# A change to a kernel

A Trainium2 kernel in raw Bass. Each change is traced through the code before it is run; then its result is given, and at the end why.

## The inputs

The reference program's inputs, by name, type and shape:

~~~text
x: float32 [16, 112, 256]
ctx_1024: float32 [16, 375, 256]
L0_xattn_Wq: float32 [256, 256]
L0_xattn_bq: float32 [256]
L0_xattn_Wk: float32 [256, 256]
L0_xattn_bk: float32 [256]
L0_xattn_Wv: float32 [256, 256]
L0_xattn_bv: float32 [256]
L0_xattn_Wo: float32 [256, 256]
L0_xattn_bo: float32 [256]
L0_ffn_classifier_weight: float32 [40, 256]
L0_ffn_e_score_correction_bias: float32 [40]
L0_ffn_gate_up_proj: float32 [40, 256, 256]
L0_ffn_down_proj: float32 [32, 256, 128]
L1_xattn_Wq: float32 [256, 256]
L1_xattn_bq: float32 [256]
L1_xattn_Wk: float32 [256, 256]
L1_xattn_bk: float32 [256]
L1_xattn_Wv: float32 [256, 256]
L1_xattn_bv: float32 [256]
L1_xattn_Wp: float32 [256, 256]
L1_xattn_bp: float32 [256]
L1_ffn_w_gate: float32 [704, 256]
L1_ffn_w_up: float32 [704, 256]
L1_ffn_w_down: float32 [256, 704]
~~~

## The kernel

This version passes the check below. Parts that the changes do not touch are left out, as marked.

~~~python
import numpy as np
import concourse.bass as bass
from concourse import mybir
from contextlib import ExitStack
F32 = mybir.dt.float32
F16 = mybir.dt.float16
U32 = mybir.dt.uint32
ALU = mybir.AluOpType
ACT = mybir.ActivationFunctionType
AX_X = mybir.AxisListType.X
B, S, D = 16, 112, 256
M = 375
KC = 125
NJ = M // KC
H, HD = 16, 16
C2 = D // 128
PAIRS = H // 2
GT, GI = 4, 4
ER, EZ, TOPK, EI = 32, 8, 6, 128
ET = ER + EZ
# ... lines 21 to 23 left out
CT = CB * S
FI = 704
FCH = [128] * 5 + [64]
# ... lines 27 to 32 stand in the diff
NW16 = 3 * 6 * D // 16 // B
EPS = 1e-5
PRED = 1.0 - 2.0 ** -22
# ... lines 36 to 42 left out
class Chain:
    def __init__(self, eng, sem):
        self.eng, self.sem, self.base, self.i, self.per, self.k = eng, sem, 0, None, 0, 0
# ... lines 46 to 51 left out
    def link(self, ins):
        ins.then_inc(self.sem, 1)
        self.k += 1
        if self.i is None:
            self.base += 1
            self.k = 0
            self.eng.wait_ge(self.sem, self.base)
        else:
            self.eng.wait_ge(self.sem, self.i * self.per + (self.base + self.k))
class Tally:
# ... lines 62 to 66 left out
    def step(self, n=1):
        self.eng.reg_add(self.reg, self.reg, n)
def build(nc, x, ctxT, attn, wc, ebias, powers, wgu, wdn, fg, fu, fd, out):
    ctx = ExitStack()
    with ctx:
        def sb(name, shape, dt=F32):
            return ctx.enter_context(nc.sbuf_tensor(name, shape, dt))
        def sem(name):
            return ctx.enter_context(nc.semaphore(name))
        kscr = nc.dram_tensor("kscr", (B, C2, 128, 2, M), F16, kind="Internal").ap()
        qscr = nc.dram_tensor("qscr", (B, C2, 128, 2, S), F16, kind="Internal").ap()
        X = sb("X", [S, B * D])
        ident = sb("ident", [128, 128])
        ident16 = sb("ident16", [128, 128], F16)
        wq = [sb(f"wq{l}", [128, C2, D]) for l in (0, 1)]
# ... lines 82 to 84 left out
        bqk = [sb(f"bqk{l}", [128, 2 * C2]) for l in (0, 1)]
        bv_sb = [sb(f"bv{l}", [128, C2]) for l in (0, 1)]
        bo_sb = [sb(f"bo{l}", [128, D]) for l in (0, 1)]
        ctx_sb = [sb(f"ctx{p}", [128, C2, M]) for p in (0, 1)]
# ... lines 89 to 91 left out
        mv = sb("mv", [128, 2 * B])
        var, nt, rstd = (sb(n, [128, B]) for n in ("var", "nt", "rstd"))
        xn = [sb(f"xn{p}", [128, D]) for p in (0, 1)]
        xT = [sb(f"xT{p}", [128, C2, S]) for p in (0, 1)]
        ksp = [sb(f"ksp{p}", [128, C2, 2, M], F16) for p in (0, 1)]
        qsp = [sb(f"qsp{p}", [128, C2, 2, S], F16) for p in (0, 1)]
        Kp = sb("Kp", [128, NR * PAIRS * M], F16)
        Qz = sb("Qz", [128, NR * PAIRS * 2 * S], F16)
# ... lines 100 to 109 left out
        xT2 = sb("xT2", [128, C2, B * S])
        wc_sb = sb("wc_sb", [128, C2, ET])
        eb_sb = sb("eb_sb", [128, ET])
        W = sb("W", [128, B * ET])
# ... lines 114 to 130 left out
        spare = Pr[0][:, :, :, :].rearrange("r j h q -> r (j h q)")
        probs, biased, gt, eq, cu, c2 = (spare[0:S, B * ET * n:B * ET * (n + 1)].rearrange("q (b e) -> q b e", e=ET)
                                         for n in range(6))
        spare1 = Pr[1][:, :, :, :].rearrange("r j h q -> r (j h q)")
        hfirst, hrest = ([spare1[:, CT * (2 * n + p):CT * (2 * n + p + 1)] for p in (0, 1)] for n in (0, 1))
        sg, hf, qh = (spare1[:, FI * n:FI * (n + 1)] for n in range(3))
        xq = spare1[:, 3 * FI:3 * FI + D]
        xqT = spare1[:, 3 * FI + D:3 * FI + D + C2 * S].rearrange("p (c q) -> p c q", c=C2)
        hT = spare1[:, 3 * FI + D + C2 * S:3 * FI + D + (C2 + 6) * S].rearrange("p (c q) -> p c q", c=6)
        kfull = [spare1[:, CH * CT + C2 * M * n:CH * CT + C2 * M * (n + 1)].rearrange("p (c m) -> p c m", c=C2)
                 for n in (0, 1)]
        at = 3 * FI + D + (C2 + 6) * S
        qrh, qch = (spare1[:, at + FI * n:at + FI * (n + 1)] for n in range(2))
        at += 2 * FI
# ... lines 145 to 150 stand in the diff
        LG0, LGW = 2 * 512, 64
        first_weights_loaded = sem("first_weights_loaded")
        x_loaded = sem("x_loaded")
# ... lines 154 to 162 left out
        x_normalised = sem("x_normalised")
        x_is_turned = sem("x_is_turned")
        xT_copied = sem("xT_copied")
        keys_projected = sem("keys_projected")
        queries_projected = sem("queries_projected")
        keys_high_ready = sem("keys_high_ready")
        keys_low_ready = sem("keys_low_ready")
        queries_high_ready = sem("queries_high_ready")
        queries_low_ready = sem("queries_low_ready")
        split_stored = [sem(f"split_stored{p}") for p in (0, 1)]
        kq_loaded = [sem(f"kq_loaded{r}") for r in range(NR)]
        values_ctx_loaded = [sem(f"values_ctx_loaded{p}") for p in (0, 1)]
# ... lines 175 to 182 left out
        col_scores_ready = sem("col_scores_ready")
# ... lines 184 to 186 left out
        out_projected = sem("out_projected")
        residual_added = sem("residual_added")
        sums_copied = sem("sums_copied")
# ... lines 190 to 195 stand in the diff
        logits_ready = sem("logits_ready")
        logits_shifted = sem("logits_shifted")
        tokens_routed = sem("tokens_routed")
# ... lines 199 to 245 left out
        def qslot(s):
            return (0, 1, 0)[s]
# ... lines 248 to 252 left out
        def _(sp):
            for par in (0, 1):
                sp.sem_inc(split_stored[par], 16)
            def load_ctx(b, par):
                sp.dma_start(ctx_sb[par][:, :, :].rearrange("p c m -> p (c m)"),
                             ctxT[bass.ds(b, 1)].rearrange("b p n -> p (b n)")).then_inc(ctx_loaded[par], 16)
            def weight(dst, src, done):
                sp.dma_start(dst[:, :, :], src.rearrange("(c p) o -> p c o", p=128)).then_inc(done, 16)
# ... lines 261 to 264 left out
            sp.dma_start(bqk[0][:, :], attn[0]["bqk"]).then_inc(first_weights_loaded, 16)
            load_ctx(1, 1)
            for l in (0, 1):
                a = attn[l]
                if l == 1:
                    weight(wq[1], a["wq"], weights_loaded)
                    weight(wk[1], a["wk"], weights_loaded)
                    sp.dma_start(bqk[1][:, :], a["bqk"]).then_inc(weights_loaded, 16)
# ... lines 273 to 285 left out
            def store_keys(b, n, par):
                for ready in (keys_high_ready, keys_low_ready):
                    sp.wait_ge(ready, n)
                sp.dma_start(kscr[bass.ds(b, 1)].rearrange("b c p s m -> p (b c) (s m)"),
                             ksp[par][:, :, :, :].rearrange("p c s m -> p c (s m)")).then_inc(split_stored[par], 16)
            def store_queries(b, n, par):
                for ready in (queries_high_ready, queries_low_ready):
                    sp.wait_ge(ready, n)
                sp.dma_start(qscr[bass.ds(b, 1)].rearrange("b c p s m -> p (b c) (s m)"),
                             qsp[par][:, :, :, :].rearrange("p c s m -> p c (s m)")).then_inc(split_stored[par], 16)
            for l in (0, 1):
# ... lines 297 to 313 stand in the diff
                    for part in (0, 1):
# ... lines 315 to 324 stand in the diff
                    load_ctx(2, 0)
                    with sp.Fori(0, B // 2 - 2) as i:
                        for par in (0, 1):
                            sp.wait_ge(keys_projected, i * 2 + (par + 3))
                            load_ctx(i * 2 + (par + 3), 1 - par)
                            store_keys(i * 2 + par, i * 2 + (par + 2), par)
                            store_queries(i * 2 + par, i * 2 + (par + 2), par)
                    sp.wait_ge(keys_projected, B - 1)
                    load_ctx(B - 1, 1)
                    sp.wait_ge(padding_set, 7)
                    for b in range(B - 4, B):
                        store_keys(b, b + 2, b % 2)
# ... lines 337 to 353 stand in the diff
                        sp.wait_ge(values_projected, 2 * (B * l + b + 1))
                        load_values_ctx(b + 2, b % 2)
# ... lines 356 to 362 stand in the diff
                        sp.dma_start(wgu_sb[e % NE][:, :, :], wgu[e].rearrange("(c p) o -> p c o", p=128)).then_inc(
                            gate_up_weights_loaded[e % NE], 16)
                        sp.dma_start(wdn_sb[e % NE][:, :], wdn[e]).then_inc(down_weights_loaded[e % NE], 16)
# ... lines 366 to 370 left out
                    sp.wait_ge(keys_projected, B + 2)
                    load_ctx(2, 0)
                    with sp.Fori(0, B // 2 - 2) as i:
                        for par in (0, 1):
                            sp.wait_ge(keys_projected, i * 2 + (B + par + 3))
                            load_ctx(i * 2 + (par + 3), 1 - par)
                            store_keys(i * 2 + par, i * 2 + (B + par + 2), par)
                    sp.wait_ge(keys_projected, 2 * B - 1)
# ... lines 379 to 384 stand in the diff
            with sp.Fori(0, B) as i:
                sp.wait_ge(ffn_added, i + 1)
# ... lines 387 to 389 left out
        def _(pool):
            nc.gpsimd.memset(onecol[:, :], 1.0).then_inc(constants_set, 1)
            nc.gpsimd.memset(warm[:, :], 0.0).then_inc(constants_set, 1)
            nc.gpsimd.memset(ident[:, :], 0.0).then_inc(ident_ready, 1)
# ... lines 394 to 400 left out
            nc.gpsimd.memset(Qz[:, :], 0.0).then_inc(padding_set, 1)
# ... lines 402 to 404 left out
            nc.gpsimd.memset(fq[64:128, 5 * D:6 * D], 0.0).then_inc(padding_set, 1)
            nc.gpsimd.memset(fq[64:128, 11 * D:12 * D], 0.0).then_inc(padding_set, 1)
# ... lines 407 to 413 stand in the diff
            pool.wait_ge(weights_loaded, NW)
            add_bias(0)
            def quantise_weights(b):
# ... lines 417 to 423 left out
                P.tensor_tensor(blocks(qrw), blocks(w0), spread(rcw[b % 2]), ALU.mult).then_inc(pool_link, 1)
                pool.wait_ge(pool_link, 7 * b + 1)
                P.tensor_tensor(qcw, qrw, qrw, ALU.mult).then_inc(pool_link, 1)
                pool.wait_ge(pool_link, 7 * b + 2)
                P.tensor_scalar(qtw, qcw, 4.0, 1.0, ALU.is_ge, ALU.add)
                P.tensor_scalar(qcw, qcw, 16.0, 1.0, ALU.is_ge, ALU.add).then_inc(pool_link, 1)
                pool.wait_ge(pool_link, 7 * b + 3)
                P.tensor_tensor(qcw, qcw, qtw, ALU.mult).then_inc(pool_link, 1)
                pool.wait_ge(pool_link, 7 * b + 4)
                P.tensor_scalar(qrw, qrw, PRED, None, ALU.mult)
                P.tensor_scalar(qcw, qcw, MAGIC, None, ALU.mult).then_inc(pool_link, 1)
                pool.wait_ge(pool_link, 7 * b + 5)
                P.tensor_tensor(qrw, qrw, qcw, ALU.add).then_inc(pool_link, 1)
                pool.wait_ge(pool_link, 7 * b + 6)
                P.tensor_tensor(qrw, qrw, qcw, ALU.subtract).then_inc(pool_link, 1)
                pool.wait_ge(pool_link, 7 * b + 7)
                P.tensor_tensor(blocks(w0), blocks(qrw), spread(scw[b % 2]), ALU.mult).then_inc(weights_quantised, 1)
            for b in range(B):
                quantise_weights(b)
            with pool.Fori(0, B // 2) as i:
                for par in (0, 1):
                    pool.wait_ge(keys_high_ready, i * 2 + (B + par + 2))
                    nc.gpsimd.tensor_tensor(ksp[par][:, :, 1, :], kfull[par], ksp[par][:, :, 0, :],
                                            ALU.subtract).then_inc(keys_low_ready, 1)
            add_bias(1)
            G = nc.gpsimd
            def over(dst, src, factor, nb, done):
                blk = lambda t: t[0:S, 0:16 * nb].rearrange("p (b e) -> p b e", e=16)
                G.tensor_tensor(blk(dst), blk(src), factor[0:S, :].rearrange("p (b o) -> p b o", o=1).broadcast_to(
                    [S, nb, 16]), ALU.mult).then_inc(done, 1)
# ... lines 454 to 489 left out
        def _(pe):
            mm = nc.tensor.matmul
            pe.wait_ge(ident_ready, 4)
            pe.sem_inc(keys_projected, 1)
# ... lines 494 to 496 left out
            def project_keys(l, g, par, nctx):
                pe.wait_ge(ctx_loaded[par], nctx)
                wait_from(pe, keys_low_ready if l == 0 else keys_high_ready, g)
# ... lines 500 to 503 left out
                last.then_inc(keys_projected, 1)
            for l in (0, 1):
                g0 = B * l
# ... lines 507 to 510 left out
                def turn_x(g, par):
                    pe.wait_ge(x_normalised, g + 1)
                    for c in range(C2):
                        last = nc.tensor.transpose(ps[:, 6 + par, c * S:(c + 1) * S],
                                                   xn[par][0:S, 128 * c:128 * c + 128], ident[0:S, 0:S])
                    last.then_inc(x_is_turned, 1)
                def project_queries(g, par):
                    pe.wait_ge(xT_copied, g + 1)
                    if not (isinstance(g, int) and g == 0):
                        pe.wait_ge(queries_low_ready, g)
                    for m in range(C2):
                        for c in range(C2):
                            last = mm(ps[:, 4 + par, m * S:(m + 1) * S], wq[l][:, c, 128 * m:128 * m + 128],
                                      xT[par][:, c, :], start=(c == 0), stop=(c == C2 - 1))
# ... lines 525 to 551 stand in the diff
                    if p == 1 and g > 0:
                        pe.wait_ge(maxima_copied, g)
                    k0, q0 = (g % NR * PAIRS + p) * M, (g % NR * PAIRS + p) * 2 * S
                    for u in (0, 1):
                        last = mm(ps[0:S, 2 * (p % 2) + u, 0:M], Qz[0:96, q0 + u * S:q0 + (u + 1) * S],
                                  Kp[0:96, k0:k0 + M], start=True, stop=True)
                    last.then_inc(row_scores_ready, 1)
                def score_cols(g, k):
                    t, j = divmod(k, NJ)
                    if k == 0:
                        pe.wait_ge(maxima_flattened, 32 * (g + 1))
                    if g * NJ * GT + k >= 2:
                        pe.wait_ge(exps_ready, g * NJ * GT + k - 1)
                    for u in (0, 1):
                        p = 2 * t + u
                        k0, q0 = (g % NR * PAIRS + p) * M + j * KC, (g % NR * PAIRS + p) * 2 * S
                        last = mm(ps[0:KC, 4 + k % 2, u * 2 * S:(u + 1) * 2 * S],
                                  Kp[0:98, k0:k0 + KC], Qz[0:98, q0:q0 + 2 * S], start=True, stop=True)
                    last.then_inc(col_scores_ready, 1)
                def sum_values(g, t):
# ... lines 572 to 575 left out
                    for j in range(NJ):
                        pe.wait_ge(exps_ready, g * NJ * GT + NJ * t + j + 1)
# ... lines 578 to 604 left out
                def project_values(g, j, c):
                    if j == 0 and c == 0:
                        pe.wait_ge(values_ctx_loaded[g % 2], 16 * (B // 2 * l + (g - g0) // 2 + 1))
# ... lines 608 to 610 left out
                    last = mm(ps[0:KC, 7, (j % 2) * D:(j % 2 + 1) * D],
                              ctx_sb[g % 2][:, c, j * KC:(j + 1) * KC], wv[l][:, c, :],
# ... lines 613 to 615 left out
                def project_out(g):
                    pe.wait_ge(values_biased, g + 1)
                    for c in range(C2):
# ... lines 619 to 636 stand in the diff
                        elif step == "M" and b < B - 1:
                            turn_maxima(g + 1)
                        elif step == "C":
                            score_cols(g, next(cols))
                        elif step == "A":
                            sum_values(g, next(sums))
                        elif step == "S" and b > 0:
                            turn_sums(g - 1)
                        elif step == "T" and b > 0:
# ... lines 646 to 653 left out
                if l == 0:
# ... lines 655 to 687 left out
                    mm(ps[0:1, 2, 0:ER], onecol[0:S, :], used[0:S, :], start=True, stop=True).then_inc(used_by_chunks, 1)
# ... lines 689 to 697 left out
                    def gate_up(e, c, bank, done):
# ... lines 699 to 703 left out
                        last.then_inc(done, 1)
                    def down(e, h, bank, done):
# ... lines 706 to 708 left out
                        last.then_inc(done, 1)
# ... lines 710 to 730 left out
                    pe.wait_ge(keys_high_ready, 2 * B + 1)
# ... lines 732 to 762 left out
            def gate_or_up(w, bank, done):
# ... lines 764 to 768 left out
                last.then_inc(done, 1)
# ... lines 770 to 807 left out
        def _(act):
            A = nc.scalar.activation
            def keys_high(l, g, i, par):
                act.wait_ge(keys_projected, g + 2)
                act.wait_ge(split_stored[par], i * (32 - 16 * l) + (32 * (B // 2 * l) + 16))
                if l == 1:
                    act.wait_ge(keys_low_ready, g)
                    for m in range(C2):
                        A(kfull[par][:, m, :], ps[:, 4 + 2 * par + m, 0:M], ACT.Identity, bias=bqk[1][:, 2 + m:3 + m])
                for m in range(C2):
                    last = A(ksp[par][:, m, 0, :], ps[:, 4 * l + 2 * par + m, 0:M], ACT.Identity,
                             bias=bqk[l][:, 2 + m:3 + m])
                last.then_inc(keys_high_ready, 1)
            for l in (0, 1):
                g0 = B * l
# ... lines 823 to 825 left out
                    act.wait_ge(experts_done, 1)
                def x_turned(g, par):
                    act.wait_ge(x_is_turned, g + 2)
# ... lines 829 to 859 stand in the diff
                    act.wait_ge(col_scores_ready, g * NJ * GT + k + 1)
                    A(Pr[g % 2][0:KC, j, GI * t:GI * t + GI, :].rearrange("r h q -> r (h q)"),
                      ps[0:KC, 4 + k % 2, 0:GI * S], ACT.Exp, scale=scale).then_inc(exps_ready, 1)
                def values_out(g):
                    act.wait_ge(values_projected, 2 * g + 1)
                    A(Vx[g % 2][0:KC, 0:2, :, 0:HD],
                      ps[0:KC, 7, :].rearrange("r (j h d) -> r j h d", j=2, d=HD), ACT.Copy).then_inc(values_copied, 1)
                def last_values_out(g):
                    act.wait_ge(values_projected, 2 * g + 2)
                    A(Vx[g % 2][0:KC, 2, :, 0:HD], ps[0:KC, 7, 0:D].rearrange("r (h d) -> r h d", d=HD),
                      ACT.Copy).then_inc(values_copied, 1)
# ... lines 871 to 875 left out
                def sums_out(g):
                    act.wait_ge(values_summed, g + 1)
                    A(Ot[:, :, :].rearrange("r t q -> r (t q)"), ps[:, 6, 0:GT * S], ACT.Copy).then_inc(sums_copied, 1)
# ... lines 879 to 894 left out
                if l == 0:
# ... lines 896 to 898 left out
                    with act.Fori(0, B // 2) as i:
                        for par in (0, 1):
# ... lines 901 to 903 left out
                            A(xT[par][:, :, :].rearrange("p c q -> p (c q)"), ps[:, par, 0:C2 * S], ACT.Copy).then_inc(router_xT_copied, 1)
# ... lines 905 to 908 left out
                    A(probs, probs, ACT.Exp).then_inc(router_exps_ready, 1)
# ... lines 910 to 917 left out
                    A(warm[:, :], warm[:, :], ACT.Silu).then_inc(silu_table_loaded, 1)
                    act.wait_ge(silu_table_loaded, 1)
                    def first_silu(e):
                        if e < ER:
                            act.wait_ge(first_gate_up_ready, e + 1)
                            A(hfirst[e % 2], ps[:, e % 2, 0:CT], ACT.Silu).then_inc(first_silu_ready, 1)
                    def rest_silu(c):
                        rest_n.step()
                        act.wait_ge(rest_gate_up_ready, rest_n.now())
                        A(hrest[c % 2], ps[:, 2 + c % 2, 0:CT], ACT.Silu).then_inc(rest_silu_ready, 1)
# ... lines 928 to 933 left out
            for k, (w, pieces) in enumerate(TURNS):
                act.wait_ge(weights_turned, k + 1)
                a, c, _ = pieces[0]
                if w < 2:
                    n = sum(FCH[a] for a, _, _ in pieces)
                    A((fgT, fuT)[w][:, c, 128 * a:128 * a + n], ps[:, k % 2, 0:n], ACT.Copy).then_inc(weights_copied, 1)
                else:
                    n, r = len(pieces) // 2, FCH[c]
                    A(fdT[0:r, c:c + n, :], ps[0:r, k % 2, 0:256 * n].rearrange("r (c o) -> r c o", o=D),
                      ACT.Copy).then_inc(weights_copied, 1)
            def xq_turned(i):
                act.wait_ge(xq_is_turned, i + 1)
                A(xqT[:, :, :].rearrange("p c q -> p (c q)"), ps[:, 4, 0:C2 * S], ACT.Copy).then_inc(xqT_copied, 1)
            def gate(i):
                act.wait_ge(ffn_gate_ready, i + 1)
                A(sg[0:S, :].rearrange("p (a b) -> p a b", a=2), ps[0:S, 0:2, 0:FI // 2], ACT.Silu).then_inc(ffn_silu_ready, 1)
            def h_turned(i):
                act.wait_ge(hq_is_turned, i + 1)
                A(hT[:, 0:3, :].rearrange("p c q -> p (c q)"), ps[:, 5, 0:3 * S], ACT.Copy).then_inc(hqT_copied, 1)
                A(hT[:, 3:5, :].rearrange("p c q -> p (c q)"), ps[:, 6, 0:2 * S], ACT.Copy).then_inc(hqT_copied, 1)
                A(hT[0:64, 5, :], ps[0:64, 6, 2 * S:3 * S], ACT.Copy).then_inc(hqT_copied, 1)
# ... lines 955 to 967 left out
        def _(dve):
            V = nc.vector
# ... lines 970 to 992 stand in the diff
            def scale_weights(b, k):
                w0 = fq[:, 16 * NW16 * b:16 * NW16 * (b + 1)]
                if k == 0:
                    ch.link(V.tensor_reduce(amw[:, :], w0.rearrange("p (b e) -> p b e", e=16), AX_X, ALU.max,
                                            apply_absolute_value=True))
                elif k == 1:
                    if b >= 2:
                        dve.wait_ge(weights_quantised, b - 1)
                    ch.link(V.tensor_scalar(scw[b % 2][:, :], amw[:, :], 1.0 / 6.0, 1e-12, ALU.mult, ALU.max))
                else:
                    V.reciprocal(rcw[b % 2][:, :], scw[b % 2][:, :]).then_inc(weight_scales_ready, 1)
            def fp4_step(p, r, c, n, k):
                if k == 0:
                    return V.tensor_scalar(c[0:p, 0:n].bitcast(U32), r[0:p, 0:n].bitcast(U32), 0x7F800000, None,
                                           ALU.bitwise_and)
                if k == 1:
                    return V.tensor_scalar(c[0:p, 0:n], c[0:p, 0:n], 1.0, MAGIC, ALU.max, ALU.mult)
                if k == 2:
                    return V.scalar_tensor_tensor(r[0:p, 0:n], r[0:p, 0:n], PRED, c[0:p, 0:n], ALU.mult, ALU.add)
                return V.tensor_tensor(r[0:p, 0:n], r[0:p, 0:n], c[0:p, 0:n], ALU.subtract)
# ... lines 1013 to 1049 stand in the diff
                    dve.wait_ge(row_scores_ready, g * PAIRS + p + 1)
                    V.tensor_reduce(ext[0:S, 2 * p:2 * p + 2], ps[0:S, 2 * (p % 2):2 * (p % 2) + 2, 0:M],
                                    AX_X, red).then_inc(row_maximum_taken, 1)
                def split_maxima(g):
                    dve.wait_ge(row_maximum_taken, (g + 1) * PAIRS)
                    ch.link(V.tensor_scalar(mm16[0:S, 0:H], ext[0:S, :], -1.0, None, ALU.mult))
                    V.scalar_tensor_tensor(mm16[0:S, H:2 * H], ext[0:S, :], -1.0, mm16[0:S, 0:H],
                                           ALU.mult, ALU.subtract).then_inc(maxima_split, 1)
                def copy_maxima(g):
                    dve.wait_ge(maxima_turned, g + 1)
                    if g > 0:
                        dve.wait_ge(maxima_flattened, 32 * g)
                    V.tensor_copy(mT[0:2 * H, :], ps[0:2 * H, 3, 400:400 + S // 2].bitcast(F16)).then_inc(maxima_copied, 1)
                def normalise(g):
# ... lines 1064 to 1066 left out
                    V.tensor_tensor(Oq[0:S, :].rearrange("q (h d) -> q h d", d=HD), sums[:, :, 0:HD],
                                    den[0:S, :].rearrange("q (h o) -> q h o", o=1).broadcast_to([S, H, HD]),
                                    ALU.mult).then_inc(values_normalised, 1)
                def residual(g, b):
# ... lines 1071 to 1073 left out
                    V.tensor_tensor(xb, xb, ps[0:S, 7, 0:D], ALU.add).then_inc(residual_added, 1)
                    dve.wait_ge(residual_added, g + 1)
                    V.bn_stats(stats[0:S, b * 6:b * 6 + 6], xb).then_inc(stats_ready, 1)
# ... lines 1077 to 1086 stand in the diff
                        if step == "max" and b < B - 1:
                            row_maximum(g + 1, next(pairs))
                        elif step == "split" and b < B - 1:
                            split_maxima(g + 1)
                        elif step == "copy" and b < B - 1:
                            copy_maxima(g + 1)
                        elif step == "normalise" and b > 0:
# ... lines 1094 to 1100 left out
                dve.wait_ge(stats_ready, g0 + B)
                if l == 0:
                    norms(True)
                    with dve.Fori(0, B // 2) as i:
                        for par in (0, 1):
                            dve.wait_ge(router_x_turned, i * 2 + (par + 1))
                            layer_norm(i * 2 + par, xn[par]).then_inc(router_x_normalised, 1)
# ... lines 1108 to 1111 left out
                    V.tensor_tensor(probs, lg, spread(top[0:S, :]), ALU.subtract).then_inc(logits_shifted, 1)
# ... lines 1113 to 1125 left out
                    src, step = eq, 1
                    while step < ET:
# ... lines 1128 to 1130 left out
                        src, step = dst, 2 * step
# ... lines 1132 to 1136 left out
                    V.scalar_tensor_tensor(w3, probs, ESCALE, gt, ALU.mult, ALU.mult).then_inc(tokens_routed, 1)
# ... lines 1138 to 1152 left out
                    def gate(h, bank, done):
                        V.tensor_tensor(h, h, ps[:, bank, CT:2 * CT], ALU.mult).then_inc(done, 1)
                    def add(e, c, bank, done):
# ... lines 1156 to 1160 left out
                        last.then_inc(done, 1)
# ... lines 1162 to 1214 left out
            def x_scales(i, par):
                ch.link(layer_norm(i, xn[0]))
                scales(S, xn[0], amx, scx[par], rcx, NX).then_inc(x_scales_ready, 1)
# ... lines 1218 to 1220 left out
            def gate_h(i, par):
                dve.wait_ge(ffn_silu_ready, i + 1)
                dve.wait_ge(ffn_up_ready, i + 1)
                V.tensor_tensor(hf[0:S, :].rearrange("p (a b) -> p a b", a=2),
                                sg[0:S, :].rearrange("p (a b) -> p a b", a=2), ps[0:S, 2:4, 0:FI // 2],
                                ALU.mult).then_inc(h_gated, 1)
# ... lines 1227 to 1260 left out
def kernel(**inputs):
# ... lines 1262 to 1265 left out
    def give(name, a):
        a = np.ascontiguousarray(a)
        arrays[name] = a
        return nc.dram_tensor(name, a.shape, mybir.dt.from_np(a.dtype), kind="ExternalInput").ap()
# ... lines 1270 to 1273 left out
    for l, wo in ((0, "o"), (1, "p")):
        p = f"L{l}_xattn_"
        bias = np.stack([g[p + "bq"][:128], g[p + "bq"][128:], g[p + "bk"][:128], g[p + "bk"][128:]], axis=1)
# ... lines 1277 to 1290 left out
~~~

## The check

Each version is built for the chip and then run in the instruction-level simulator with its race detector on. The run must end, and the outputs must be finite and agree with the reference within bounds. A version can fail by a data race, a semaphore race, a deadlock, NaN or inf, wrong values, a read of memory that it has not written, or a refusal by the build. The simulator fills memory that was never written with NaN and refuses most reads of bytes that still belong to an earlier tile.

## Change 1, to the kernel above

~~~diff
--- before.py
+++ after.py
@@ -27,6 +27,10 @@
 NR = 4
 NE = 4
 PE_FIRST = "R R V V R V V R W R W R R R M"
+PE_FRONT = "turn project turn project turn R R project R R turn R R project R R M V V V V W W"
+DVE_FRONT = "low norm norm norm low max max max max low max max max max split low copy"
+QG = 4
+NG = B // QG
 PE_ORDER = "R R V C C V R C V C R V C R S C R C W C W R C R C T A A C C M O A A"
 DVE_ORDER = "max q max q max q max max max normalise max max split copy residual"
 ACT_ORDER = "exp exp exp exp values exp exp exp exp last exp exp turned exp exp sums"
@@ -145,6 +149,10 @@
         qrx, qcx = (spare1[:, at + D * n:at + D * (n + 1)] for n in range(2))
         fgT, fuT = (spare[:, C2 * FI * n:C2 * FI * (n + 1)].rearrange("p (c o) -> p c o", c=C2) for n in (0, 1))
         fdT = spare[:, 2 * C2 * FI:2 * C2 * FI + 6 * D].rearrange("p (c o) -> p c o", c=6)
+        xns = [spare[:, D * b:D * (b + 1)] for b in range(B)]
+        xTs = [spare1[:, C2 * QG * S * g:C2 * QG * S * (g + 1)].rearrange("p (c n) -> p c n", c=C2) for g in range(NG)]
+        qsps = xT2[:, :, :].rearrange("p c n -> p (c n)").bitcast(F16).rearrange(
+            "p (g b c s q) -> p g b c s q", g=NG, b=QG, c=C2, s=2)
         qrw, qcw, qtw = (xT2[:, 0, 16 * NW16 * n:16 * NW16 * (n + 1)] for n in range(3))
         ps = ctx.enter_context(nc.psum_tensor("ps", [128, 8, 512], F32))
         psf = ps[:, :, :].rearrange("p k n -> p (k n)")
@@ -190,6 +198,14 @@
         sums_turned = sem("sums_turned")
         values_normalised = sem("values_normalised")
         values_are_turned = sem("values_are_turned")
+        group_normalised = sem("group_normalised")
+        group_turned = sem("group_turned")
+        group_xT_copied = sem("group_xT_copied")
+        group_projected = sem("group_projected")
+        group_high_ready = sem("group_high_ready")
+        group_low_ready = sem("group_low_ready")
+        group_stored = sem("group_stored")
+        first_queries_loaded = sem("first_queries_loaded")
         router_x_normalised = sem("router_x_normalised")
         router_x_turned = sem("router_x_turned")
         router_xT_copied = sem("router_xT_copied")
@@ -297,17 +313,23 @@
                 def load_values_ctx(b, par):
                     sp.dma_start(ctx_sb[par][:, :, :].rearrange("p c m -> p (c m)"), ctxT[b]).then_inc(
                         values_ctx_loaded[par], 16)
-                def load_kq(b):
-                    k0, q0 = b % NR * PAIRS * M, b % NR * PAIRS * 2 * S
+                def load_keys(b):
+                    k0 = b % NR * PAIRS * M
                     for s in range(3):
                         kd = kscr[b, :, :, kslot(s)].rearrange("c (p r) m -> r (c p) m", r=32)
                         sp.dma_start(Kp[32 * s:32 * s + 32, k0:k0 + PAIRS * M].rearrange(
                             "r (p m) -> r p m", p=PAIRS), kd).then_inc(kq_loaded[b % NR], 16)
+                def load_queries(b0, nb, done):
+                    q0 = b0 % NR * PAIRS * 2 * S
+                    for s in range(3):
                         for a in (0, 1):
-                            qd = qscr[b, :, :, qslot(s)].rearrange("c (p a r) m -> a r (c p) m", a=2, r=HD)[a]
+                            qd = qscr[b0:b0 + nb, :, :, qslot(s)].rearrange("b c (p a r) m -> a r (b c p) m", a=2, r=HD)[a]
                             r0 = 32 * s + HD * a
-                            sp.dma_start(Qz[r0:r0 + HD, q0:q0 + PAIRS * 2 * S].rearrange(
-                                "r (p a q) -> r p a q", p=PAIRS, a=2)[:, :, a, :], qd).then_inc(kq_loaded[b % NR], 16)
+                            sp.dma_start(Qz[r0:r0 + HD, q0:q0 + nb * PAIRS * 2 * S].rearrange(
+                                "r (p a q) -> r p a q", p=nb * PAIRS, a=2)[:, :, a, :], qd).then_inc(done, 16)
+                def load_kq(b):
+                    load_keys(b)
+                    load_queries(b, 1, kq_loaded[b % NR])
                 def flatten(b):
                     sp.wait_ge(maxima_copied, B * l + b + 1)
                     q0 = b % NR * PAIRS * 2 * S
@@ -315,10 +337,9 @@
                         sp.dma_start(Qz[96 + part:97 + part, q0:q0 + PAIRS * 2 * S].rearrange("o (h q) -> o h q", q=S),
                                      mT[H * part:H * part + H, :]).then_inc(maxima_flattened, 16)
                 def load_first(b):
-                    sp.wait_ge(split_stored[b], (32 if l == 0 else 32 * (B // 2) + 16 * (B // 2) + 16) + 16)
+                    sp.wait_ge(split_stored[b], 32 + 16)
                     load_kq(b)
-                    if l == 0:
-                        sp.wait_ge(keys_projected, B + b)
+                    sp.wait_ge(keys_projected, B + b)
                     load_values_ctx(b, b)
                 if l == 0:
                     sp.wait_ge(keys_projected, 2)
@@ -337,17 +358,20 @@
                         store_queries(b, b + 2, b % 2)
                         if b in (B - 3, B - 2):
                             load_first(b - (B - 3))
+                    for par in (0, 1):
+                        sp.wait_ge(split_stored[par], 32 * (B // 2) + 16)
+                    load_kq(2)
                 else:
-                    with sp.Fori(0, B // 2 - 2) as i:
-                        for par in (0, 1):
-                            store_queries(i * 2 + par, i * 2 + (B + par + 2), par)
-                    for b in range(B - 4, B):
-                        store_queries(b, B + b + 2, b % 2)
-                        if b in (B - 3, B - 2):
-                            load_first(b - (B - 3))
-                for par in (0, 1):
-                    sp.wait_ge(split_stored[par], 32 * (B // 2) * (l + 1) + 16)
-                load_kq(2)
+                    for g in range(NG):
+                        sp.wait_ge(group_high_ready, g + 1)
+                        sp.wait_ge(group_low_ready, g + 1)
+                        sp.dma_start(qscr[QG * g:QG * (g + 1)].rearrange("b c p s m -> p (b c) (s m)"),
+                                     qsps[:, g].rearrange("p b c s q -> p (b c) (s q)")).then_inc(group_stored, 16)
+                        if g == 0:
+                            sp.wait_ge(group_stored, 16)
+                            load_queries(0, 1, first_queries_loaded)
+                        elif g == 1:
+                            load_queries(1, QG - 1, first_queries_loaded)
                 flatten(0)
                 for b in range(B - 1):
                     if b + 2 < B:
@@ -356,7 +380,10 @@
                     if b + 3 < B:
                         if b > 0:
                             sp.wait_ge(col_scores_ready, NJ * GT * (B * l + b))
-                        load_kq(b + 3)
+                        if l == 1 and b == 1:
+                            sp.wait_ge(group_stored, 16 * NG)
+                        if l == 0 or b > 0:
+                            load_kq(b + 3)
                     flatten(b + 1)
                 if l == 0:
                     def load_expert(e):
@@ -379,6 +406,15 @@
                     load_ctx(B - 1, 1)
                     for b in range(B - 4, B):
                         store_keys(b, B + b + 2, b % 2)
+                    for par in (0, 1):
+                        sp.wait_ge(split_stored[par], 48 * (B // 2) + 16)
+                    sp.wait_ge(col_scores_ready, NJ * GT * B)
+                    for b in range(NR):
+                        load_keys(b)
+                    sp.wait_ge(keys_projected, 2 * B)
+                    for b in (0, 1):
+                        sp.dma_start(ctx_sb[b][:, :, :].rearrange("p c m -> p (c m)"), ctxT[b]).then_inc(
+                            values_ctx_loaded[b], 16)
                     for e in range(NE, ER):
                         sp.wait_ge(first_gate_up_ready, e - NE + 3)
                         load_expert(e)
@@ -407,7 +443,7 @@
             pool.wait_ge(padding_set, 6)
             nc.gpsimd.memset(fq[:, 12 * D + 2 * FI:18 * D], 0.0).then_inc(padding_set, 1)
             def add_bias(l):
-                pool.wait_ge(x_normalised, B * l + B)
+                pool.wait_ge(group_normalised if l else x_normalised, B)
                 with pool.Fori(0, B) as i:
                     xb = X[:, bass.ds(i * D, D)]
                     nc.gpsimd.tensor_tensor(xb, xb, bo_sb[l][0:S, :], ALU.add).then_inc(bias_added, 1)
@@ -525,27 +561,43 @@
                     last.then_inc(queries_projected, 1)
                 if l == 0:
                     project_keys(0, 0, 0, 16)
-                turn_x(g0, 0)
-                turn_x(g0 + 1, 1)
-                project_queries(g0, 0)
-                with pe.Fori(0, B // 2 - 1) as i:
-                    for k in (1, 2):
-                        g = i * 2 + (g0 + k)
-                        if l == 0:
+                    turn_x(0, 0)
+                    turn_x(1, 1)
+                    project_queries(0, 0)
+                    with pe.Fori(0, B // 2 - 1) as i:
+                        for k in (1, 2):
+                            g = i * 2 + k
                             project_keys(0, g, k % 2, i * 16 + (16 + 16 * (k // 2)))
-                        turn_x(g + 1, 1 - k % 2)
-                        project_queries(g, k % 2)
-                if l == 0:
+                            turn_x(g + 1, 1 - k % 2)
+                            project_queries(g, k % 2)
                     project_keys(0, B - 1, 1, 8 * B)
-                project_queries(g0 + B - 1, 1)
-                if l == 0:
+                    project_queries(B - 1, 1)
                     pe.wait_ge(weights_loaded, NW)
                     pe.wait_ge(constants_set, 2)
                     pe.wait_ge(padding_set, 7)
-                pe.wait_ge(queries_low_ready, g0 + B + 1)
-                pe.wait_ge(keys_low_ready, g0 + B + 1)
-                pe.wait_ge(keys_high_ready, g0 + B + 1)
-                pe.wait_ge(queries_high_ready, g0 + B + 1)
+                    pe.wait_ge(queries_low_ready, B + 1)
+                    pe.wait_ge(keys_low_ready, B + 1)
+                    pe.wait_ge(keys_high_ready, B + 1)
+                    pe.wait_ge(queries_high_ready, B + 1)
+                def turn_group(q):
+                    pe.wait_ge(group_normalised, QG * (q + 1))
+                    if q >= 2:
+                        pe.wait_ge(group_xT_copied, q)
+                    for c in range(C2):
+                        for k in range(QG):
+                            last = nc.tensor.transpose(ps[:, (4 if q else 0) + c, k * S:(k + 1) * S],
+                                                       xns[QG * q + k][0:S, 128 * c:128 * c + 128], ident[0:S, 0:S])
+                    last.then_inc(group_turned, 1)
+                def project_group(q):
+                    pe.wait_ge(group_xT_copied, q + 1)
+                    if q >= 2:
+                        pe.wait_ge(group_high_ready, q)
+                        pe.wait_ge(group_low_ready, q)
+                    for m in range(C2):
+                        for c in range(C2):
+                            last = mm(ps[:, (6 if q else 2) + m, 0:QG * S], wq[1][:, c, 128 * m:128 * m + 128],
+                                      xTs[q][:, c, :], start=(c == 0), stop=(c == C2 - 1))
+                    last.then_inc(group_projected, 1)
                 def score_rows(g, p):
                     if g * PAIRS + p >= 2:
                         pe.wait_ge(row_maximum_taken, g * PAIRS + p - 1)
@@ -619,18 +671,31 @@
                         last = mm(ps[0:S, 7, 0:D], On[:, c, :], wo[l][:, c, :], start=(c == 0), stop=(c == C2 - 1))
                     last.then_inc(out_projected, 1)
                 def keys_here(b):
-                    pe.wait_ge(kq_loaded[b % NR], 9 * 16 * (B // NR * l + b // NR + 1))
-                keys_here(0)
+                    pe.wait_ge(kq_loaded[b % NR], 16 * (9 * (b // NR + 1) if l == 0 else 9 * (B // NR + b // NR) + 3))
+                    if l == 1 and b < NR:
+                        pe.wait_ge(first_queries_loaded, 16 * (6 if b == 0 else 12))
+                if l == 0:
+                    keys_here(0)
                 for b in range(-1, B):
                     g = g0 + b
                     if 0 <= b < B - 1:
                         keys_here(b + 1)
                     rows, cols, sums = iter(range(PAIRS)), iter(range(NJ * GT)), iter(range(GT))
                     values = iter([(j, c) for j in range(NJ) for c in range(C2)])
-                    for step in (PE_FIRST if b < 0 else PE_ORDER).split():
-                        if step == "R" and b < B - 1:
-                            score_rows(g + 1, next(rows))
+                    turns, projects = iter(range(NG)), iter(range(NG))
+                    for step in ((PE_FRONT if l else PE_FIRST) if b < 0 else PE_ORDER).split():
+                        if step == "turn":
+                            turn_group(next(turns))
+                        elif step == "project":
+                            project_group(next(projects))
+                        elif step == "R" and b < B - 1:
+                            p = next(rows)
+                            if l == 1 and b < 0 and p == 0:
+                                keys_here(0)
+                            score_rows(g + 1, p)
                         elif step in ("V", "W") and b < B - 1:
+                            if l == 1 and b < 0:
+                                pe.wait_ge(group_low_ready, NG)
                             project_values(g + 1, *next(values))
                             if step == "W":
                                 values_begun = g + 2
@@ -829,31 +894,36 @@
                     A(xT[par][:, :, :].rearrange("p c q -> p (c q)"), ps[:, 6 + par, 0:C2 * S], ACT.Identity).then_inc(xT_copied, 1)
                 def queries_high(g, i, par):
                     act.wait_ge(queries_projected, g + 1)
-                    if l == 1:
-                        act.wait_ge(split_stored[par], i * 16 + (32 * (B // 2) + 16 * (B // 2) + 16))
                     for m in range(C2):
                         last = A(qsp[par][:, m, 0, :], ps[:, 4 + par, m * S:(m + 1) * S], ACT.Identity,
                                  bias=bqk[l][:, m:m + 1])
                     last.then_inc(queries_high_ready, 1)
                 if l == 0:
                     keys_high(0, 0, 0, 0)
-                x_turned(g0, 0)
-                x_turned(g0 + 1, 1)
-                queries_high(g0, 0, 0)
-                with act.Fori(0, B // 2 - 1) as i:
-                    for k in (1, 2):
-                        g = i * 2 + (g0 + k)
-                        if l == 0:
+                    x_turned(0, 0)
+                    x_turned(1, 1)
+                    queries_high(0, 0, 0)
+                    with act.Fori(0, B // 2 - 1) as i:
+                        for k in (1, 2):
+                            g = i * 2 + k
                             keys_high(0, g, i + k // 2, k % 2)
-                        x_turned(g + 1, 1 - k % 2)
-                        queries_high(g, i + k // 2, k % 2)
-                if l == 0:
+                            x_turned(g + 1, 1 - k % 2)
+                            queries_high(g, i + k // 2, k % 2)
                     keys_high(0, B - 1, B // 2 - 1, 1)
-                queries_high(g0 + B - 1, B // 2 - 1, 1)
-                if l == 0:
+                    queries_high(B - 1, B // 2 - 1, 1)
                     act.wait_ge(weights_loaded, NW)
                     act.wait_ge(padding_set, 7)
                     act.wait_ge(constants_set, 2)
+                else:
+                    for q in range(NG):
+                        act.wait_ge(group_turned, q + 1)
+                        t = 4 if q else 0
+                        A(xTs[q], ps[:, t:t + 2, 0:QG * S], ACT.Copy).then_inc(group_xT_copied, 1)
+                        act.wait_ge(group_projected, q + 1)
+                        for m in range(C2):
+                            last = A(qsps[:, q, :, m, 0, :], ps[:, (6 if q else 2) + m, 0:QG * S].rearrange(
+                                "p (b q) -> p b q", q=S), ACT.Identity, bias=bqk[1][:, m:m + 1])
+                        last.then_inc(group_high_ready, 1)
                 scale = 0.25 if l == 0 else -0.25
                 def exps(g, k):
                     t, j = divmod(k, NJ)
@@ -970,23 +1040,23 @@
             ch = Chain(dve, dve_link)
             def hold():
                 V.memset(junk[:, :], 0.0)
-            def norms(have_stats):
+            def norms(have_stats, b0=0, b1=B):
                 if not have_stats:
-                    for b in range(B):
+                    for b in range(b0, b1):
                         last = V.bn_stats(stats[0:S, 6 * b:6 * b + 6], X[:, b * D:(b + 1) * D])
                     ch.link(last)
-                for b in range(B):
+                for b in range(b0, b1):
                     last = V.bn_aggr(mv[0:S, 2 * b:2 * b + 2], stats[0:S, 6 * b:6 * b + 6])
                 ch.link(last)
-                mva = mv[0:S, :].rearrange("p (b e) -> p b e", e=2)
-                ch.link(V.tensor_scalar(var[0:S, :], mva[:, :, 1], EPS, None, ALU.add))
-                ch.link(V.tensor_scalar(nt[0:S, :].bitcast(U32), var[0:S, :].bitcast(U32), 1, None, ALU.logical_shift_right))
-                ch.link(V.tensor_scalar(rstd[0:S, :].bitcast(U32), nt[0:S, :].bitcast(U32), -1.0, float(0x5F3759DF),
-                                        ALU.mult, ALU.add))
+                mva = mv[0:S, 2 * b0:2 * b1].rearrange("p (b e) -> p b e", e=2)
+                v, h, r = (a[0:S, b0:b1] for a in (var, nt, rstd))
+                ch.link(V.tensor_scalar(v, mva[:, :, 1], EPS, None, ALU.add))
+                ch.link(V.tensor_scalar(h.bitcast(U32), v.bitcast(U32), 1, None, ALU.logical_shift_right))
+                ch.link(V.tensor_scalar(r.bitcast(U32), h.bitcast(U32), -1.0, float(0x5F3759DF), ALU.mult, ALU.add))
                 for _ in range(3):
-                    ch.link(V.scalar_tensor_tensor(nt[0:S, :], rstd[0:S, :], -0.5, rstd[0:S, :], ALU.mult, ALU.mult))
-                    ch.link(V.tensor_tensor(nt[0:S, :], nt[0:S, :], var[0:S, :], ALU.mult))
-                    ch.link(V.scalar_tensor_tensor(rstd[0:S, :], nt[0:S, :], 1.5, rstd[0:S, :], ALU.add, ALU.mult))
+                    ch.link(V.scalar_tensor_tensor(h, r, -0.5, r, ALU.mult, ALU.mult))
+                    ch.link(V.tensor_tensor(h, h, v, ALU.mult))
+                    ch.link(V.scalar_tensor_tensor(r, h, 1.5, r, ALU.add, ALU.mult))
             def layer_norm(b, dst):
                 return V.tensor_scalar(dst[0:S, :], X[:, bass.ds(b * D, D)], mv[0:S, bass.ds(b * 2, 1)],
                                        rstd[0:S, bass.ds(b, 1)], ALU.subtract, ALU.mult)
@@ -1013,37 +1083,44 @@
             dve.wait_ge(x_loaded, 16)
             for l in (0, 1):
                 g0 = B * l
-                norms(False)
+                norms(False, 0, B if l == 0 else QG)
                 def split_low(g, par):
-                    if l == 0:
-                        dve.wait_ge(keys_high_ready, g + 2)
-                        for m in range(C2):
-                            last = V.scalar_tensor_tensor(ksp[par][:, m, 1, :], ps[:, 2 * par + m, 0:M],
-                                                          bqk[l][:, 2 + m:3 + m], ksp[par][:, m, 0, :],
-                                                          ALU.add, ALU.subtract)
-                        last.then_inc(keys_low_ready, 1)
+                    dve.wait_ge(keys_high_ready, g + 2)
+                    for m in range(C2):
+                        last = V.scalar_tensor_tensor(ksp[par][:, m, 1, :], ps[:, 2 * par + m, 0:M],
+                                                      bqk[l][:, 2 + m:3 + m], ksp[par][:, m, 0, :],
+                                                      ALU.add, ALU.subtract)
+                    last.then_inc(keys_low_ready, 1)
                     dve.wait_ge(queries_high_ready, g + 2)
                     for m in range(C2):
                         last = V.scalar_tensor_tensor(qsp[par][:, m, 1, :], ps[:, 4 + par, m * S:(m + 1) * S],
                                                       bqk[l][:, m:m + 1], qsp[par][:, m, 0, :], ALU.add, ALU.subtract)
                     last.then_inc(queries_low_ready, 1)
-                for b in (0, 1):
-                    layer_norm(b, xn[b]).then_inc(x_normalised, 1)
-                dve.wait_ge(x_is_turned, g0 + 2)
-                layer_norm(2, xn[0]).then_inc(x_normalised, 1)
+                def norm_group(q):
+                    for b in range(QG * q, QG * (q + 1)):
+                        layer_norm(b, xns[b]).then_inc(group_normalised, 1)
+                def low_group(q):
+                    dve.wait_ge(group_high_ready, q + 1)
+                    for m in range(C2):
+                        last = V.scalar_tensor_tensor(qsps[:, q, :, m, 1, :], ps[:, (6 if q else 2) + m, 0:QG * S].rearrange(
+                            "p (b q) -> p b q", q=S), bqk[1][:, m:m + 1], qsps[:, q, :, m, 0, :], ALU.add, ALU.subtract)
+                    last.then_inc(group_low_ready, 1)
                 if l == 0:
+                    for b in (0, 1):
+                        layer_norm(b, xn[b]).then_inc(x_normalised, 1)
+                    dve.wait_ge(x_is_turned, g0 + 2)
+                    layer_norm(2, xn[0]).then_inc(x_normalised, 1)
                     dve.wait_ge(first_weights_loaded, NW0)
-                with dve.Fori(0, B // 2 - 2) as i:
-                    for par in (0, 1):
-                        g = i * 2 + (g0 + par)
-                        dve.wait_ge(x_is_turned, g + 3)
-                        layer_norm(i * 2 + (par + 3), xn[1 - par]).then_inc(x_normalised, 1)
-                        split_low(g, par)
-                dve.wait_ge(x_is_turned, g0 + B - 1)
-                layer_norm(B - 1, xn[1]).then_inc(x_normalised, 1)
-                for b in range(B - 4, B):
-                    split_low(g0 + b, b % 2)
-                if l == 0:
+                    with dve.Fori(0, B // 2 - 2) as i:
+                        for par in (0, 1):
+                            g = i * 2 + (g0 + par)
+                            dve.wait_ge(x_is_turned, g + 3)
+                            layer_norm(i * 2 + (par + 3), xn[1 - par]).then_inc(x_normalised, 1)
+                            split_low(g, par)
+                    dve.wait_ge(x_is_turned, g0 + B - 1)
+                    layer_norm(B - 1, xn[1]).then_inc(x_normalised, 1)
+                    for b in range(B - 4, B):
+                        split_low(g0 + b, b % 2)
                     dve.wait_ge(weights_loaded, NW)
                 red = ALU.max if l == 0 else ALU.min
                 def row_maximum(g, p):
@@ -1077,10 +1154,26 @@
                 if l == 0:
                     dve.wait_ge(ffn_weights_loaded, 16 * 5)
                     dve.wait_ge(padding_set, 7)
-                for p in range(PAIRS):
-                    row_maximum(g0, p)
-                split_maxima(g0)
-                copy_maxima(g0)
+                if l == 0:
+                    for p in range(PAIRS):
+                        row_maximum(g0, p)
+                    split_maxima(g0)
+                    copy_maxima(g0)
+                else:
+                    norm_group(0)
+                    norms(False, QG, B)
+                    norm, low, pairs = iter(range(1, NG)), iter(range(NG)), iter(range(PAIRS))
+                    for step in DVE_FRONT.split():
+                        if step == "norm":
+                            norm_group(next(norm))
+                        elif step == "low":
+                            low_group(next(low))
+                        elif step == "max":
+                            row_maximum(g0, next(pairs))
+                        elif step == "split":
+                            split_maxima(g0)
+                        elif step == "copy":
+                            copy_maxima(g0)
                 for b in range(B):
                     g, pairs, steps = g0 + b, iter(range(PAIRS)), iter(range(3))
                     for step in DVE_ORDER.split():
~~~

### Trace

1. Hunks, in order.
 - Constants: `PE_FRONT`, `DVE_FRONT`, `QG = 4`, `NG = 4`.
 - Views: `xns` (16 x 256 columns of `Pr[0]`), `xTs` (4 x 896 columns of `Pr[1]`), `qsps` (`xT2` as F16).
 - Eight semaphores, among them `group_stored` and `first_queries_loaded`.
 - SP: `load_kq` is split into `load_keys` and `load_queries`. The layer 1 front stores queries per group. Keys and the first contexts of layer 1 load before the later experts.
 - Pool: `add_bias(1)` waits on `group_normalised`.
 - PE: `turn_group` and `project_group` on banks 0-7; `keys_here` has new counts; `PE_FRONT` mixes the steps.
 - ACT: group copies and high halves.
 - DVE: `norms` takes a range; `norm_group`, `low_group` and the `DVE_FRONT` order are new.

2. Shapes. `qsps` needs 4*4*2*2*112 = 7168 F16 elements, and `xT2` holds 2*1792 fp32 = 7168 halves. A group output is 448 fp32 = 1792 B, inside one 2 KiB bank. In the store, `(b c)` merges on both sides, since the b stride is twice the c stride. In `load_queries`, the strides of b, c and p in `qscr` are 57344, 28672 and 7168, so `(b c p)` merges. The destination for `load_queries(1, 3)` has 24 pairs from slot 1, ending at slot 3. These fit.

3. Does `xTs` overwrite live bytes? Groups 2 and 3 reach columns 1792 to 3584 of `Pr[1]`, and `kfull` starts at `CH * CT`, whose factors are left out; overlap is assumed. Pool reads `kfull` and then increments `keys_low_ready`. SP passes `store_keys(15, 33, 1)`, which waits for both `keys_high_ready` and `keys_low_ready`, before `load_expert(e)` for e >= 4. ACT's front follows `act.wait_ge(experts_done, 1)`. That chain closes it. `qsps` over `xT2` has the same shelter, and Pool's `qrw` use precedes its keys loop.

4. Early contexts. `sp.wait_ge(keys_projected, 2 * B)` is 32, which means g = 30 is done. Is `ctx_sb[1]` still being read by g = 31? The earlier `store_keys(15, B + 17, 1)` waits for `keys_high_ready` 33, and `keys_high` of g = 31 waits for `keys_projected` 33. The overwrite is ordered. The split total 48*8+16 = 400 equals 16 + 256 + 128.

5. Order of PE and DVE in layer 1. turn 0 and project 0 let ACT make high 1, DVE low 0, then norms 1-3. turn 1, project 1 and turn 2 follow. R0 and R1 feed max 0 and 1; project 2 wants low 2, which precedes max 0. R2 and R3 precede turn 3. R4 and R5 need max 2 and 3. project 3 wants low 3, which DVE gives after four maxima. R6 and R7 follow, then split, M, the last low and copy; M needs only `maxima_split`. V waits for `group_low_ready` 4, and that low needs project 3 and, in DVE's order, the maxima and split before it, whose R steps all precede V. No cycle appears.

6. PSUM. turn 2 waits for `group_xT_copied` 2 and turn 3 for 3 on banks 4 and 5. project 2 and 3 wait for high and low of the previous group on banks 6 and 7. R0 takes banks 0 and 1 after xT copy 1. R1 takes banks 2 and 3, which `low_group(0)` reads: `keys_here(0)` needs query loads that SP issues after `group_low_ready` 1. V's bank 7 is guarded by `pe.wait_ge(group_low_ready, NG)`. Banks are ordered.

7. DRAM. SP waits for `group_stored` 16 before the query loads for batches 0 to 3, all in group 0. `load_kq(4)` at b = 1 follows `sp.wait_ge(group_stored, 16 * NG)`. The reads are covered.

8. Counts of `kq_loaded`. Slot r ends layer 0 at 9*4*16 = 576. Layer 1 adds three loads, 624 = 16*(36+3), as `keys_here` asks for b < 4. For b = 4 it asks 16*(45+3), the nine further loads. Those are issued after `col_scores_ready` 12*17, when PE has already passed the first wait on slot 0. Clean.

9. Counts of `first_queries_loaded`. `load_queries(0, 1, ...)` issues 3*2 = 6 DMAs, 96. `load_queries(1, QG - 1, ...)` issues another six, total 192. PE waits with `16 * (6 if b == 0 else 12)`. Can the second six be in flight while PE waits for 96?
 Between the two loads SP has only `sp.wait_ge(group_high_ready, 2)`, `sp.wait_ge(group_low_ready, 2)` and the store of group 1. No wait on the first loads stands there.

10. Is the second issue held behind PE's first wait by another path? `group_high_ready` 2 needs `group_projected` 2, and in `PE_FRONT` the second `project` precedes the first `R`, where `keys_here(0)` stands. `group_low_ready` 2 is the second `low` of DVE, ahead of the first `max`. Neither depends on `first_queries_loaded`. SP may thus issue all twelve DMAs before PE passes 96.

11. Does the SP queue order them? The Trainium skill's DMA page says completion is not FIFO per issuing engine, and warns that when two DMAs in flight share a semaphore, increments of the later can fill the count of the earlier. HWDGE also writes 16 - k at once. So 96 can be reached by, for example, five whole loads of batch 0 plus 16 counts of the second set. PE would then read `Qz[0:96, ...]` of slot 0 with sixteen rows still the old layer's queries. The wait is ambiguous.

12. Comparison inside the kernel. `values_ctx_loaded`, `split_stored` and `kq_loaded` are kept per slot or parity, and `group_stored` is waited to 16 before the second store is issued. `first_queries_loaded` is the new semaphore with a partial wait beside unordered increments. The later wait for 192 is the full total and is sound.

13. Remaining places. `norms(False, QG, B)` touches only columns 4 to 15 of `mv`, `var`, `nt` and `rstd`, while group 0 reads 0 to 3. `add_bias(1)` waits for 16 normalisations, after the statistics reads on DVE. `exps` writes `Pr[0]` only after `col_scores_ready`, behind all the PE transposes. These hold.

14. Weighing. Buffers, banks and step order close. The fault is the wait for 96 on `first_queries_loaded`, which either set of six loads can help to meet. The first place a detector meets it is PE's `keys_here(0)` of layer 1; stale values are its consequence only on some schedules. The remaining doubt is whether the detector treats DMAs of one queue as ordered. The forecast is a semaphore race.

Verdict before the run: it fails with a semaphore race (chance of passing: 22 in 100).

### Result

The version failed with a semaphore race.

~~~text
SemaphoreRace: SP (I-594) increments semaphore 154:first_queries_loaded from 96 to 112 and is not ordered after PE (I-7397)'s wait for it >= 96, which can be met by SP (I-585) (incremented it to 16), SP (I-586) (incremented it to 32), SP (I-587) (incremented it to 48), SP (I-588) (incremented it to 64), SP (I-589) (incremented it to 80), SP (I-590) (incremented it to 96) and also by SP (I-586) (incremented it to 32), SP (I-587) (incremented it to 48), SP (I-588) (incremented it to 64), SP (I-589) (incremented it to 80), SP (I-590) (incremented it to 96) and this update: on hardware the wait may pass after either.
~~~

## Trying a fix

Steps 9 to 11 found this fault: I-585 to I-590 are batch 0's six loads, and I-594 adds 16 while PE's I-7397 waits for 96. A repair can separate the two sets' counts; two semaphores do so without holding the second set back.

~~~diff
--- before.py
+++ after.py
@@ -206,5 +206,5 @@
         group_low_ready = sem("group_low_ready")
         group_stored = sem("group_stored")
-        first_queries_loaded = sem("first_queries_loaded")
+        first_queries_loaded = [sem(f"first_queries_loaded{n}") for n in (0, 1)]
         router_x_normalised = sem("router_x_normalised")
         router_x_turned = sem("router_x_turned")
@@ -370,7 +370,7 @@
                         if g == 0:
                             sp.wait_ge(group_stored, 16)
-                            load_queries(0, 1, first_queries_loaded)
+                            load_queries(0, 1, first_queries_loaded[0])
                         elif g == 1:
-                            load_queries(1, QG - 1, first_queries_loaded)
+                            load_queries(1, QG - 1, first_queries_loaded[1])
                 flatten(0)
                 for b in range(B - 1):
@@ -674,5 +674,5 @@
                     pe.wait_ge(kq_loaded[b % NR], 16 * (9 * (b // NR + 1) if l == 0 else 9 * (B // NR + b // NR) + 3))
                     if l == 1 and b < NR:
-                        pe.wait_ge(first_queries_loaded, 16 * (6 if b == 0 else 12))
+                        pe.wait_ge(first_queries_loaded[min(b, 1)], 16 * 6)
                 if l == 0:
                     keys_here(0)
~~~

Each semaphore now receives exactly six increments of 16, and each wait asks for the full 96, so no later load can help to meet either. Batches 1 to 3 still follow PE's wait for batch 0 in program order. One more semaphore is needed; the reported index 154 suggests room below 256. The main remaining risk is a fault in the rest of the new front that this race hid, perhaps in a left-out part. A pass is likely. Chance of passing: 77 in 100.

The patched version passed the check.

The run confirms that two semaphores, each awaited at its full 96, remove the race, and that no fault behind it stops the check; the patched version was not run on a chip. The patch cures the fault. It gives up no overlap, since the second set may still be issued before PE's first wait passes, and costs one more semaphore.

## Why change 1 failed

The deciding rule is in the message and in the Trainium skill's DMA page: a count below the full total, which increments from two unordered sets of DMAs can reach in more than one way, does not tell which set has landed. Before the change, batch 0's queries used `kq_loaded[0]`, awaited at the full total of its nine loads; the slot's next loads came behind `col_scores_ready`, after PE's wait.

A chip could be harmed: PE could read layer 0 queries in part of `Qz` slot 0. The stale read itself was not run.

The trace in hindsight. Step 11 decided it, resting on the count in step 9 and on step 10, which showed that no path through PE or DVE holds back the second issue. Recounted, `16*(36+3)` = 624 and 48*8+16 = 400 agree with the code, as do the six-and-six loads. One detail of step 13 is false: `mv` has two columns per batch, so `norms(False, QG, B)` touches its columns 8 to 31 and group 0 reads 0 to 7. Columns 4 to 15 and 0 to 3 hold only for `var`, `nt` and `rstd`. The ranges are still disjoint, so the step's conclusion stands. Step 3 assumed where `kfull` starts, since `CH` is left out, and step 5's claim about M rests on the unprinted body of `turn_maxima`. The first result settles the doubt in step 14 for this wait: the detector does not take the increments of these DMAs of one SP queue as landing in order. The patched version keeps the buffers, banks and step order of steps 2 to 8 unchanged.

To carry over. When a change splits a load into stages on one DMA semaphore, check for each partial wait whether every later increment is ordered after that wait, or after the increments that it counted. If one is ordered after neither, the count does not say which loads have landed.
